# A change to a kernel

A Trainium2 kernel in raw Bass. Each change is traced through the code before it is run; then its result is given, and at the end why.

## The inputs

The reference program's inputs, by name, type and shape:

~~~text
L0_attn_x: float32 [2, 2048, 256]
L0_attn_W_q: float32 [256, 256]
L0_attn_W_k: float32 [256, 256]
L0_attn_W_v: float32 [256, 256]
L0_attn_W_o: float32 [256, 256]
L0_ffn_w_router: float32 [256, 16]
L0_ffn_w_fc: float32 [16, 256, 128]
L0_ffn_w_gate: float32 [16, 256, 128]
L0_ffn_w_proj: float32 [16, 128, 256]
L0_c: float32 [2, 256]
L0_wmod: float32 [256, 1536]
L1_attn_Wq: float32 [256, 256]
L1_attn_Wk: float32 [256, 256]
L1_attn_Wv: float32 [256, 256]
L1_attn_Wo: float32 [256, 256]
L1_ffn_W_qkv: float32 [256, 768]
L1_ffn_b_qkv: float32 [768]
L1_ffn_W_gate: float32 [256, 8]
L1_ffn_b_gate: float32 [8]
L1_ffn_W_experts: float32 [8, 256, 256]
L1_ffn_b_experts: float32 [8, 256]
L1_c: float32 [2, 256]
L1_wmod: float32 [256, 1536]
~~~

## The kernel

This version passes the check below. Parts that the changes do not touch are left out, as marked.

~~~python
from collections import namedtuple
from contextlib import ExitStack
import numpy as np
import concourse.bass as bass
from concourse import mybir
ALU = mybir.AluOpType
ACT = mybir.ActivationFunctionType
AX = mybir.AxisListType
F32 = mybir.dt.float32
BF16 = mybir.dt.bfloat16
F32R = mybir.dt.float32r
I32 = mybir.dt.int32
U32 = mybir.dt.uint32
ds = bass.ds
P = 128
B, T, D = 2, 2048, 256
NH, HD = 16, 16
NT = B * T // P
TPB = T // P
G = 512
TPG = G // P
GPB = T // G
KH = D // P
HG = 4
# ... lines 25 to 34 left out
E0, CAP = 16, 256
SLOTS = E0 * B * CAP
# ... lines 37 to 64 left out
    sb, pb, sem = allocators(ctx, nc, tag)
# ... lines 66 to 108 left out
    sb, pb, sem = allocators(ctx, nc, tag)
# ... lines 110 to 144 left out
    sb, _, sem = allocators(ctx, nc, tag)
# ... lines 146 to 231 left out
        split_store(sync, io, sp, n, 1, q, paired=paired)
# ... lines 233 to 241 left out
        sb, pb, sem = allocators(ctx, nc, "qkv0")
# ... lines 243 to 256 left out
        place = lambda i, slot: (2 * i + slot, i // (GPB // 2), i % (GPB // 2) * 2 + slot)
# ... lines 258 to 503 left out
def softmax_attention(nc, m, io, ai, tag, zero_slots=False, last=False):
    with ExitStack() as ctx:
        sb, pb, sem = allocators(ctx, nc, tag)
        q_sb, k_sb = ai.q, [ai.k[0], sb("k_sb1", [P, PAIRS, T], F32R)]
        v_sb = sb("v_sb", [P, 2, TPB, VROW])
        probs = sb("probs", [P, 2, HG, G])
# ... lines 510 to 563 left out
        def store_end(eng, r):
            out = io.out.rearrange("(t p) d -> p t d", p=P)
            eng.wait_ge(end_added, r + 1)
            tiles = slice(END0 + r * E2, END0 + (r + 1) * E2)
# ... lines 568 to 604 left out
        def _(pool):
# ... lines 606 to 615 left out
            if last:
                pool.wait_ge(rows_set, 4)
                for i in range(B * GPB):
# ... lines 619 to 622 left out
                    for k in range(2):
                        for t in range(TPG):
                            pool.wait_ge(exp_done, (2 * (2 * TPG * i + k * TPG + t) + 4) * HG)
                            nc.gpsimd.indirect_dma_start(
                                out=got[:, k, t], out_offset=None, in_=io.tile_out,
                                in_offset=bass.IndirectOffsetOnAxis(ap=m.get_at[:, b, k, tile + t:tile + t + 1], axis=0),
                                bounds_check=B * ROWS_B - 1, oob_is_err=False).then_inc(got_in, 16)
# ... lines 630 to 652 left out
        def _(pe):
# ... lines 654 to 678 left out
            def values(n, j, u, it, part):
# ... lines 680 to 688 left out
                for h in range(HG):
                    last = nc.tensor.matmul(o_ps[32 * h:32 * h + AUG, cols], v_sb[:, j // GPB % 2, u, h * AUG:(h + 1) * AUG],
                                            probs[:, u % 2, h, cols], start=(u == 0 and part == 0), stop=(u == KT - 1),
                                            skip_group_check=True)
# ... lines 693 to 733 left out
        def _(act):
            def exps(n, j, u, h):
# ... lines 736 to 751 left out
        def _(dve):
# ... lines 753 to 786 left out
            if last:
                gate = m.gates[:, 1, 1, NIT - 1].unsqueeze(1).broadcast_to([P, E2, D])
                dve.wait_ge(moe_added, B * GPB)
                for r in range(2):
                    att, xs = m.att[:, NIT - 1, TPB - (2 - r) * E2:TPB - (1 - r) * E2], m.x[:, END0 + r * E2:END0 + (r + 1) * E2]
                    dve.wait_ge(end_loaded[r], 16)
                    nc.vector.tensor_tensor(att, att, gate, ALU.mult).then_inc(end_scaled, 1)
                    dve.wait_ge(end_scaled, r + 1)
                    nc.vector.tensor_tensor(xs, xs, att, ALU.add).then_inc(end_added, 1)
            dve.wait_ge(slot_taken, NEEDED)
def wo_buffers(ctx, nc, tag, aT_ps, y_ps):
    sb, _, sem = allocators(ctx, nc, tag)
# ... lines 799 to 804 left out
        last = nc.tensor.transpose(wo.aT_ps[:, half, t * P:(t + 1) * P], wo.a[:, t, half * P:(half + 1) * P], m.ident[:])
# ... lines 806 to 810 left out
        for kh in range(KH):
# ... lines 812 to 820 left out
def wo_vector(nc, dve, m, wo, n):
    for pair in range(2):
        dve.wait_ge(wo.y_ready, n * 2 + pair + 1)
        xs = m.x[:, ds(n * TPG + 2 * pair, 2)]
        nc.vector.tensor_tensor(xs, xs, wo.y_ps[:, 2 * pair:2 * pair + 2], ALU.add).then_inc(wo.x_added, 1)
ROUTE_STEPS = 2 + 1 + 1 + 1 + TPG + TPG + 1 + 2
def route_buffers(ctx, nc, tag, E):
    sb, pb, sem = allocators(ctx, nc, tag)
    return named(
        E=E, logits=sb("rt_logits", [P, TPG, E]), mx=sb("rt_mx", [P, TPG]), e=sb("rt_e", [P, TPG, E]),
        tot=sb("rt_tot", [P, TPG]), p=sb("rt_p", [P, TPG, E]), top=sb("rt_top", [P, TPG, 8]),
        idx=sb("rt_idx", [P, TPG, 8], U32), idx_f=sb("rt_idx_f", [P, TPG, 2]), hot=sb("rt_hot", [P, 2, TPG, E]),
        logits_ready=sem("rt_logits_ready"), shifted=sem("rt_shifted"), exp_ready=sem("rt_exp_ready"), step=sem("rt_step"))
def route_scalar(nc, act, rt, n):
    act.wait_ge(rt.shifted, n + 1)
    nc.scalar.activation(rt.e[:], rt.logits[:], ACT.Exp).then_inc(rt.exp_ready, 1)
def route_vector(nc, dve, m, rt, n, logits_ps, bias=None):
    E = rt.E
# ... lines 839 to 844 left out
    wide = lambda a: a.unsqueeze(2).broadcast_to([P, TPG, E])
    dve.wait_ge(rt.logits_ready, n + 1)
# ... lines 847 to 851 left out
    step(nc.vector.reduce_max(rt.mx[:], rt.p[:], AX.X))
    steps_done()
    nc.vector.tensor_tensor(rt.logits[:], rt.p[:], wide(rt.mx[:]), ALU.subtract).then_inc(rt.shifted, 1)
    dve.wait_ge(rt.exp_ready, n + 1)
    step(nc.vector.reduce_sum(rt.tot[:], rt.e[:], AX.X))
    steps_done()
    step(nc.vector.reciprocal(rt.tot[:], rt.tot[:]))
    steps_done()
    step(nc.vector.tensor_tensor(rt.p[:], rt.e[:], wide(rt.tot[:]), ALU.mult))
    steps_done()
    settle(dve, m)
    for t in range(TPG):
        step(nc.vector.max(rt.top[:, t], rt.p[:, t]))
    steps_done()
    settle(dve, m)
    for t in range(TPG):
        step(nc.vector.max_index(rt.idx[:, t], rt.top[:, t], rt.p[:, t]))
    steps_done()
    step(nc.vector.tensor_copy(rt.idx_f[:], rt.idx[:, :, 0:2]))
    steps_done()
    for k in range(2):
        step(nc.vector.tensor_tensor(rt.hot[:, k], wide(rt.idx_f[:, :, k]),
                                     m.iota[:, 0:E].unsqueeze(1).broadcast_to([P, TPG, E]), ALU.is_equal))
    steps_done()
    assert done[0] == ROUTE_STEPS
def finish_layer0(nc, m, io):
    with ExitStack() as ctx:
        sb, pb, sem = allocators(ctx, nc, "post0")
        N, S = B * GPB, 2 * TPB
        w, w_gated, w_router = sb("w", [P, KH, D]), sb("w_gated", [P, B, KH, D]), sb("w_router", [P, KH, E0])
        aT, hT = sb("aT", [P, KH, G]), sb("hT", [P, 2, KH, G])
        stats, mv = sb("stats", [P, 2, TPG, 6]), sb("mv", [P, N, TPG, 2])
        std, rstd = sb("std", [P, N, TPG]), sb("rstd", [P, N, TPG])
        aT_ps, y_ps, zT_ps = pb("aT_ps", [P, KH, G]), pb("y_ps", [P, TPG, D]), pb("zT_ps", [P, KH, G])
        logits_ps = pb("logits_ps", [P, B, 2, TPB, E0])
        upto_ps = [logits_ps[:, b].rearrange("p k t e -> p (k t) e") for b in range(B)]
        probs, logits = sb("probs", [P, TPB, E0]), sb("logits", [P, TPB, E0])
        exps, mx, tot = sb("exps", [P, TPB, E0]), sb("mx", [P, TPB]), sb("tot", [P, TPB])
        top, idx, idx_f = sb("top", [P, TPB, 8]), sb("idx", [P, TPB, 8], U32), sb("idx_f", [P, TPB, 2])
        ones = sb("ones", [P, P], BF16)
        place = sb("place", [P, S, E0])
        pos, base, over, spot = sb("pos", [P, S]), sb("base", [P, S]), sb("over", [P, S]), sb("spot", [P, 2, S])
        put_at = sb("put_at", [P, B, 2, TPB], I32)
        loaded, w_ready, ones_set = sem("loaded"), sem("w_ready"), sem("ones_set")
        a_turned, aT_copied, y_ready, x_added = sem("a_turned"), sem("aT_copied"), sem("y_ready"), sem("x_added")
        stats_done, var_ready, std_ready, rstd_ready = sem("stats_done"), sem("var_ready"), sem("std_ready"), sem("rstd_ready")
# ... lines 898 to 903 stand in the diff
        w_gf, w_pr = sb("w_gf", [P, E0, KH, 2 * HID]), sb("w_pr", [P, E0, D])
        att = sb("att", [P, GPB, TPG, D])
        att_in, w_in = [sem(f"att_in{r}") for r in range(GPB)], sem("w_in")
        slot_hT = sb("slot_hT", [P, 2, KH, CAP])
        act_gate, hid = sb("act_gate", [P, 2, CAP]), sb("hid", [P, 2, CAP])
        y = sb("y", [P, RING, IT, D])
        rT_ps = y_ps[:].rearrange("p (r h) n -> p r h n", r=2)
        gf_ps = zT_ps[:].rearrange("p r (v n) -> p r v n", v=2)
        out_ps = aT_ps[:].rearrange("p r (t n) -> p r t n", t=IT)
        item_loaded, item_stored = [sem(f"item_loaded{r}") for r in range(RING)], [sem(f"item_stored{r}") for r in range(RING)]
        turned, shift_ready, gf_ready, silu_ready, hid_ready = sem("turned"), sem("shift_ready"), sem("gf_ready"), sem("silu_ready"), sem("hid_ready")
# ... lines 915 to 920 stand in the diff
            def load_rows(b, q):
                sync.dma_start(att[:, q], io.att_rows[b, q * G:(q + 1) * G].rearrange("(t p) d -> p t d", p=P)).then_inc(att_in[q], 16)
            sync.dma_start(w[:], io.l0_wo).then_inc(loaded, 16)
            load_rows(0, 0)
            sync.dma_start(w_router[:], io.w_router).then_inc(loaded, 16)
# ... lines 926 to 928 left out
            weights = [(w_gf[:, 0:EH], gate_fc[:, 0:EH]), (w_gf[:, EH:E0], gate_fc[:, EH:E0]), (w_pr[:], io.w_proj.rearrange("e p n -> p e n"))]
# ... lines 930 to 934 left out
            def load(i):
                b, e, r = i // E0, i % E0, i % RING
                if e == 0:
                    sync.wait_ge(rows_put[b], 16 * 2 * TPB)
                sync.dma_start(rows[:, r], tiles(io.slot_rows)[b, e]).then_inc(item_loaded[r], 16)
            for i in range(RING):
# ... lines 941 to 966 stand in the diff
            for kh in range(KH):
                nc.gpsimd.tensor_copy(m.next_wqk_hi[:, kh], m.next_w_qk[:, kh]).then_inc(next_hi, 1)
            for kh in range(KH):
                pool.wait_ge(next_hi, kh + 1)
                nc.gpsimd.tensor_tensor(m.next_wqk_lo[:, kh], m.next_w_qk[:, kh], m.next_wqk_hi[:, kh].bitcast(F32),
                                        ALU.subtract).then_inc(next_lo, 1)
            for r in range(RING):
                pool.wait_ge(item_stored[r], 16 * (E0 // RING))
            for t in range(TPG):
                for k in range(2):
                    nc.gpsimd.indirect_dma_start(
                        out=m.next_got[:, t, k], out_offset=None, in_=io.slot_out[0:SLOTS // B],
                        in_offset=bass.IndirectOffsetOnAxis(ap=m.get_at[:, 0, k, t:t + 1], axis=0),
                        bounds_check=SLOTS // B - 1, oob_is_err=False).then_inc(next_rows, 16)
# ... lines 981 to 983 left out
        def _(pe):
# ... lines 985 to 1000 left out
            def turn_normed(n):
                pe.wait_ge(h_ready, n * KH)
                for t in range(TPG):
                    pe.wait_ge(z_ready, n * TPG + t + 1)
                    for half in range(KH):
                        last = nc.tensor.transpose(zT_ps[:, half, t * P:(t + 1) * P], m.z_all[:, n * TPG + t, half * P:(half + 1) * P], m.ident[:])
                last.then_inc(zT_ready, 1)
            def route(n):
                pe.wait_ge(h_ready, n * KH + KH)
                for t in range(TPG):
                    for kh in range(KH):
# ... lines 1012 to 1025 stand in the diff
                if i >= 2:
                    pe.wait_ge(shift_ready, (i - 1) * KH)
                for t in range(IT):
                    for half in range(KH):
                        last = nc.tensor.transpose(rT_ps[:, i % 2, half, t * P:(t + 1) * P], rows[:, r, t, half * P:(half + 1) * P], m.ident[:])
                last.then_inc(turned, 1)
            def gate_fc(i):
# ... lines 1033 to 1035 left out
                for v in range(2):
                    for kh in range(KH):
                        last = nc.tensor.matmul(gf_ps[:, i % 2, v], w_gf[:, i % E0, kh, v * HID:(v + 1) * HID], slot_hT[:, i % 2, kh],
                                                start=(kh == 0), stop=(kh == KH - 1))
                last.then_inc(gf_ready, 1)
            def project_item(i):
# ... lines 1042 to 1044 left out
                for t in range(IT):
                    last = nc.tensor.matmul(out_ps[:, i % 2, t], hid[:, i % 2, t * P:(t + 1) * P], w_pr[:, i % E0], start=True, stop=True)
# ... lines 1047 to 1050 left out
            turn(0)
            for s in range(N):
                if s + 1 < N:
                    turn(s + 1)
                if s == GPB + 1:
                    route(GPB - 1)
                project(s)
                if s >= 1:
# ... lines 1059 to 1070 stand in the diff
            turn_item(1)
            pe.wait_ge(h_ready, N * KH)
            gate_fc(0)
            for i in range(ITEMS):
                if i + 2 < ITEMS:
                    turn_item(i + 2)
                if i + 1 < ITEMS:
# ... lines 1078 to 1080 left out
        def _(act):
# ... lines 1082 to 1089 left out
            def shift(n):
                act.wait_ge(zT_ready, n + 1)
                if n >= 2:
                    act.wait_ge(logits_ready, n - 1)
# ... lines 1094 to 1113 stand in the diff
                if i >= 2:
                    act.wait_ge(gf_ready, i - 1)
                for half in range(KH):
                    nc.scalar.activation(slot_hT[:, i % 2, half], rT_ps[:, i % 2, half], ACT.Identity, bias=m.modv[:, 0, 2, half, b:b + 1],
# ... lines 1118 to 1126 left out
            for i in range(1, ITEMS):
                if i + 1 < ITEMS:
# ... lines 1129 to 1131 left out
        def _(dve):
            done = [0]
            def step_done(*instructions):
                for ins in instructions:
                    ins.then_inc(step, 1)
                    done[0] += 1
                dve.wait_ge(step, done[0])
            def add(n):
                for pair in range(2):
                    dve.wait_ge(y_ready, n * 2 + pair + 1)
                    xs = m.x[:, n * TPG + 2 * pair:n * TPG + 2 * pair + 2]
                    nc.vector.tensor_tensor(xs, xs, y_ps[:, 2 * pair:2 * pair + 2], ALU.add).then_inc(x_added, 1)
# ... lines 1144 to 1151 left out
            def normalize(n):
                dve.wait_ge(std_ready, n + 1)
                nc.vector.reciprocal(rstd[:, n], std[:, n]).then_inc(rstd_ready, 1)
                dve.wait_ge(rstd_ready, n + 1)
# ... lines 1156 to 1214 stand in the diff
                    dve.wait_ge(out_ready, i - 1)
                nc.vector.tensor_tensor(hid[:, i % 2], act_gate[:, i % 2], gf_ps[:, i % 2, 1], ALU.mult).then_inc(hid_ready, 1)
            def scale(i):
                b, r = i // E0, i % RING
                dve.wait_ge(out_ready, i + 1)
                if i >= RING:
                    dve.wait_ge(item_stored[r], 16 * (i // RING))
                gate = m.gates[:, 0, 1, b].unsqueeze(1).broadcast_to([P, IT, D])
                nc.vector.tensor_tensor(y[:, r], out_ps[:, i % 2], gate, ALU.mult).then_inc(y_scaled, 1)
            hidden(0)
            for i in range(ITEMS):
                if i + 1 < ITEMS:
                    hidden(i + 1)
                scale(i)
def linear_attention(nc, m, io):
    with ExitStack() as ctx:
        sb, pb, sem = allocators(ctx, nc, "lin")
# ... lines 1232 to 1234 left out
        qk_ps = pb("qk_ps", [P, 4, G])
        kv_ps = pb("kv_ps", [P, 2 * D])
        o_ps = pb("o_ps", [P, NHG, P])
# ... lines 1238 to 1273 left out
        def _(pool):
            nc.gpsimd.memset(va[:].rearrange("p r (h c) -> p (r h) c", c=AUG)[:, :, HD:AUG], 1.0).then_inc(ones_set, 1)
            def low_parts(n):
                for half in range(KH):
                    pool.wait_ge(h_hi_ready, n * KH + half + 1)
                    nc.gpsimd.tensor_tensor(h_lo[:, half], ln.hT[:, half], h_hi[:, half].bitcast(F32), ALU.subtract).then_inc(h_lo_ready, 1)
            for tile in range(TPG, NT):
# ... lines 1281 to 1285 left out
                for k in range(2):
                    nc.gpsimd.indirect_dma_start(
                        out=got[:, t, k], out_offset=None, in_=io.slot_out,
                        in_offset=bass.IndirectOffsetOnAxis(ap=m.get_at[:, tile // TPB, k, tile % TPB:tile % TPB + 1], axis=0),
                        bounds_check=SLOTS - 1, oob_is_err=False).then_inc(rows_in[t], 16)
# ... lines 1291 to 1294 left out
        def _(pe):
# ... lines 1296 to 1320 left out
            def values(c, t, part):
                pe.wait_ge(masked_ready, c * 2 + part + 1)
                for g in (part, 2 + part):
                    for h in range(HG):
                        hh = g * HG + h
                        last = nc.tensor.matmul(o_ps[HW * h:HW * h + AUG, g], va[:, t % 2, hh * AUG:(hh + 1) * AUG],
                                                masked[:, t % 2, 2 * part + h // 2, g // 2 * 2 + h % 2], start=False, stop=True,
                                                skip_group_check=True)
# ... lines 1329 to 1412 left out
        def _(act):
# ... lines 1414 to 1423 left out
            def shift_and_split(n, b):
                act.wait_ge(ln.zT_ready, n + 1)
                for half in range(KH):
# ... lines 1427 to 1429 left out
                    nc.scalar.activation(h_hi[:, half], ln.hT[:, half], ACT.Copy).then_inc(h_hi_ready, 1)
# ... lines 1431 to 1460 left out
        def _(dve):
            def add_rows(n, b, tile, k, first=False):
                for t in range(TPG):
# ... lines 1464 to 1470 left out
                    nc.vector.scalar_tensor_tensor(x, got[:, t, k], p, x, ALU.mult, ALU.add).then_inc(row_added, 1)
            def relu(halves, n, first):
                for i, a in enumerate(halves):
                    dve.wait_ge(qk_ready, n * 4 + first + i + 1)
                    nc.vector.tensor_scalar(qkT[:, a], qk_ps[:, a], 0.0, EPS_LIN, ALU.max, ALU.add).then_inc(qk_copied, 1)
            def divide(n, t):
# ... lines 1477 to 1479 left out
                nc.vector.tensor_scalar(den[:], heads[:, :, HD], EPS_LIN, None, ALU.add).then_inc(den_step, 1)
                dve.wait_ge(den_step, c * 2 + 1)
                nc.vector.reciprocal(den[:], den[:]).then_inc(den_step, 1)
# ... lines 1483 to 1485 left out
                nc.vector.tensor_tensor(wo.a[:, t].rearrange("p (h c) -> p h c", c=HD), heads[:, :, 0:HD],
                                        den[:].unsqueeze(2).broadcast_to([P, NH, HD]), ALU.mult).then_inc(wo.a_ready, 1)
            def group(b, q, last_one=False):
                n = group_of(b, q)
                b_next, tile = next_group(b, q)
                for t in range(TPG):
                    c = n * TPG + t
                    dve.wait_ge(s_ready, c + 1)
                    for part in range(2):
                        banks = slice(2 * part, 2 * part + 2)
                        nc.vector.tensor_tensor(masked[:, t % 2, banks].rearrange("p r e n -> p (r e) n"),
                                                qk_ps[:, banks].rearrange("p r (e n) -> p (r e) n", n=P),
                                                m.triu[:].unsqueeze(1).broadcast_to([P, NHH, P]), ALU.mult).then_inc(masked_ready, 1)
# ... lines 1499 to 1502 left out
                    nc.vector.tensor_tensor(kv_new[:].rearrange("p a (h c) -> p a h c", c=AUG),
                                            st_ps.rearrange("p (a h c) -> p a h c", a=2, c=AUG),
                                            head_of[:].unsqueeze(1).unsqueeze(3).broadcast_to([P, 2, NHH, AUG]),
                                            ALU.mult).then_inc(st_masked, 1)
# ... lines 1507 to 1509 left out
                    nc.vector.tensor_tensor(state, state, kv_new[:].rearrange("p a (h c) -> p a h c", c=AUG), ALU.add).then_inc(st_added, 1)
# ... lines 1511 to 1530 left out
            for b in range(B):
                for kh in range(KH):
                    nc.vector.tensor_tensor(wo.w_gated[:, b, kh], wo.w[:, kh], m.gates[:, 1, 0, b], ALU.mult).then_inc(wo.w_ready, 1)
# ... lines 1534 to 1538 left out
                    group(b, q)
            group(B - 1, GPB - 1, last_one=True)
            dve.wait_ge(wo.x_added, B * GPB * 2)
TILES, ITEM = 40, 2
# ... lines 1543 to 1549 stand in the diff
        N, S = B * GPB, 2 * TPB
        w_qkv, b_qk, b_v = sb("w_qkv", [P, KH, 3 * D]), sb("b_qk", [P, 4]), sb("b_v", [P, D])
        w_gate, b_gate = sb("w_gate", [P, KH, E1]), sb("b_gate", [P, E1])
        w_exp = sb("w_exp", [P, KH, E1 * D])
        bias, ones_r = sb("bias", [BROWS, E1 * D], F32R), sb("ones_r", [BROWS, P], F32R)
        stats, mv = sb("stats", [P, 2, TPG, 6]), sb("mv", [P, N, TPG, 2])
        std, rstd = sb("std", [P, N, TPG]), sb("rstd", [P, N, TPG])
        z_all = sb("z_all", [P, NT, D])
        b_raw = z_all[0:BROWS, NT - 2 * TPG:NT].rearrange("p t d -> p (t d)")
        bias_set, bias_loaded, bias_hi, bias_lo = sem("bias_set"), sem("bias_loaded"), sem("bias_hi"), sem("bias_lo")
        hT = sb("hT", [P, 2, KH, G])
        parts = sb("parts", [P, 2, 4, NPART, G], F32R)
        va = sb("va", [P, TPG, NH * AUG])
        zT_ps, qk_ps, v_ps = pb("zT_ps", [P, KH, G]), pb("qk_ps", [P, 4, G]), pb("v_ps", [P, TPG, D])
        logits_ps = zT_ps[:, 0, 0:TPG * E1].rearrange("p (t e) -> p t e", e=E1)
        stats_done, var_ready, std_ready, rstd_ready = sem("stats_done"), sem("var_ready"), sem("std_ready"), sem("rstd_ready")
        z_ready, zT_ready, h_ready = sem("z_ready"), sem("zT_ready"), sem("h_ready")
# ... lines 1567 to 1570 left out
        logits, lowered, exps, probs = sb("logits", [P, TPB, E1]), sb("lowered", [P, TPB, E1]), sb("exps", [P, TPB, E1]), sb("probs", [P, TPB, E1])
        mx, tot = sb("mx", [P, TPB]), sb("tot", [P, TPB])
        top, idx, idx_f = sb("top", [P, TPB, 8]), sb("idx", [P, TPB, 8], U32), sb("idx_f", [P, TPB, 2])
        hot, ones = sb("hot", [P, B, S + 1, E1], BF16), sb("ones", [P, P], BF16)
        steps, tile_no, up_to = sb("steps", [P, STEPS_E]), sb("tile_no", [P, TILES]), sb("up_to", [P, E1, E1])
        over, cum, place = sb("over", [P, E1, STEPS_E]), sb("cum", [P, E1, E1]), sb("place", [P, S, E1])
        n_tiles, end, first = sb("n_tiles", [P, E1]), sb("end", [P, E1]), sb("first", [P, E1])
        spot = sb("spot", [P, S])
        past, which_f, which = sb("past", [1, TILES, E1 - 1]), sb("which_f", [1, TILES]), sb("which", [1, B, TILES], I32)
        counts_ps = [v_ps[:, 0:2].rearrange("p t d -> p (t d)"), zT_ps[:, 1]]
        upto_ps = [c[:, 0:(S + 1) * E1].rearrange("p (s e) -> p s e", e=E1) for c in counts_ps]
        logits_ready, logits_taken, lowered_ready, exp_ready = sem("logits_ready"), sem("logits_taken"), sem("lowered_ready"), sem("exp_ready")
        chosen_ready, counted, count_read, step = sem("chosen_ready"), sem("counted"), sem("count_read"), sem("step")
        put_ready, which_ready, rows_put = sem("put_ready"), sem("which_ready"), [sem(f"rows_put{b}") for b in range(B)]
        ITEMS, RING = B * ITEMS_B, 4
# ... lines 1586 to 1591 left out
        item_loaded, item_stored = [sem(f"item_loaded{r}") for r in range(RING)], [sem(f"item_stored{r}") for r in range(RING)]
        turned, shift_ready, out_ready, y_copied = sem("turned"), sem("shift_ready"), sem("out_ready"), sem("y_copied")
        by_item = lambda dram: dram.rearrange("(i t p) d -> i p t d", t=ITEM, p=P)
# ... lines 1595 to 1597 left out
        def _(sync):
# ... lines 1599 to 1601 left out
            for row in (0, BROWS // 2):
# ... lines 1603 to 1609 left out
            for n in range(N):
# ... lines 1611 to 1621 left out
            def load(i):
                if i % ITEMS_B == 0:
                    sync.wait_ge(rows_put[i // ITEMS_B], 16 * S)
                sync.dma_start(rows[:, i % RING], by_item(io.slot_rows)[i]).then_inc(item_loaded[i % RING], 16)
            for r in range(2):
# ... lines 1627 to 1639 stand in the diff
        @block.gpsimd
        def _(pool):
            nc.gpsimd.memset(va[:].rearrange("p t (h c) -> p (t h) c", c=AUG)[:, :, HD:AUG], 1.0).then_inc(ones_set, 1)
            nc.gpsimd.memset(ones[:], 1.0).then_inc(ones_set, 1)
            nc.gpsimd.memset(hot[:, :, S], 0.0).then_inc(ones_set, 1)
# ... lines 1645 to 1649 left out
            for b in range(B):
                pool.wait_ge(put_ready, b + 1)
                pool.wait_ge(z_ready, (b + 1) * TPB)
                for k in range(2):
                    for t in range(TPB):
                        nc.gpsimd.indirect_dma_start(
                            out=io.slot_rows, out_offset=bass.IndirectOffsetOnAxis(ap=m.get_at[:, b, k, t:t + 1], axis=0),
                            in_=z_all[:, b * TPB + t], in_offset=None,
                            bounds_check=B * ROWS_B - 1, oob_is_err=False).then_inc(rows_put[b], 16)
            for b in range(B):
                pool.wait_ge(rows_put[b], 16 * S)
        @block.tensor
        def _(pe):
            def turn_normed(n):
# ... lines 1664 to 1666 left out
                for t in range(TPG):
                    pe.wait_ge(z_ready, n * TPG + t + 1)
# ... lines 1669 to 1671 left out
            def gate(n):
# ... lines 1673 to 1677 left out
                last.then_inc(logits_ready, 1)
# ... lines 1679 to 1686 left out
            def project_values(n):
                if n > 0:
                    pe.wait_ge(v_copied, n * 2)
                for pair in value_pairs(n):
                    if n == GPB and pair == 0:
                        pe.wait_ge(count_read, 1)
# ... lines 1693 to 1697 left out
            def count(b):
                pe.wait_ge(chosen_ready, 2 * b + 2)
                if b == 0:
                    pe.wait_ge(v_copied, GPB * 2)
                else:
                    pe.wait_ge(h_ready, N * KH)
                out, hots = upto_ps[b], hot[:, b]
                nc.tensor.matmul(counts_ps[b][:, 0:(S + 1) * E1], m.triu_b[:], hots.rearrange("p s e -> p (s e)"), start=True, stop=False, skip_group_check=True)
                for s in range(S):
                    last = nc.tensor.matmul(out[:, s + 1:S + 1], ones[:], hots[:, s:s + 1].broadcast_to([P, S - s, E1]),
                                            start=False, stop=(s == S - 1), skip_group_check=True)
                last.then_inc(counted, 1)
            def turn_item(i):
                pe.wait_ge(item_loaded[i % RING], 16 * (i // RING + 1))
                if i >= 2:
                    pe.wait_ge(shift_ready, (i - 1) * KH)
                elif i == 0:
                    pe.wait_ge(logits_taken, N)
                else:
                    pe.wait_ge(count_read, B)
# ... lines 1718 to 1720 left out
                last.then_inc(turned, 1)
            def product(i):
# ... lines 1723 to 1725 left out
                if i == 0:
# ... lines 1727 to 1729 left out
                    pe.wait_ge(v_copied, N * 2)
# ... lines 1731 to 1733 left out
                if i >= 2:
                    pe.wait_ge(y_copied, i - 1)
# ... lines 1736 to 1769 left out
        def _(act):
# ... lines 1771 to 1780 left out
            def exponents(b):
                act.wait_ge(lowered_ready, b + 1)
                nc.scalar.activation(exps[:], lowered[:], ACT.Exp).then_inc(exp_ready, 1)
# ... lines 1784 to 1830 left out
        def _(dve):
            done = [0]
            def step_done(*instructions):
                for ins in instructions:
                    ins.then_inc(step, 1)
                    done[0] += 1
                dve.wait_ge(step, done[0])
# ... lines 1838 to 1856 left out
            wide = lambda a: a.unsqueeze(2).broadcast_to([P, TPB, E1])
# ... lines 1858 to 1861 left out
            def choose(b):
                dve.wait_ge(exp_ready, b + 1)
                step_done(nc.vector.reduce_sum(tot[:], exps[:], AX.X))
                step_done(nc.vector.reciprocal(tot[:], tot[:]))
                step_done(nc.vector.tensor_tensor(probs[:], exps[:], wide(tot[:]), ALU.mult))
                settle(dve, m)
                step_done(*[nc.vector.max(top[:, t], probs[:, t]) for t in range(TPB)])
                settle(dve, m)
                step_done(*[nc.vector.max_index(idx[:, t], top[:, t], probs[:, t]) for t in range(TPB)])
                step_done(nc.vector.tensor_copy(m.top_p[:, b], top[:, :, 0:2].rearrange("p t k -> p k t")),
                          nc.vector.tensor_copy(idx_f[:], idx[:, :, 0:2]))
                for k in range(2):
                    nc.vector.tensor_tensor(hot[:, b, k * TPB:(k + 1) * TPB], wide(idx_f[:, :, k]),
                                            m.iota[:, 0:E1].unsqueeze(1).broadcast_to([P, TPB, E1]), ALU.is_equal).then_inc(chosen_ready, 1)
                dve.wait_ge(chosen_ready, 2 * b + 2)
            def positions(b):
                upto, hots = upto_ps[b], hot[:, b, 0:S]
                dve.wait_ge(counted, b + 1)
                step_done(nc.vector.tensor_tensor(over[:], upto[:, S].unsqueeze(2).broadcast_to([P, E1, STEPS_E]),
                                                  steps[:].unsqueeze(1).broadcast_to([P, E1, STEPS_E]), ALU.is_gt))
                step_done(nc.vector.reduce_sum(n_tiles[:], over[:], AX.X))
                step_done(nc.vector.tensor_tensor(cum[:], n_tiles[:].unsqueeze(1).broadcast_to([P, E1, E1]), up_to[:], ALU.mult))
                step_done(nc.vector.reduce_sum(end[:], cum[:], AX.X))
                step_done(nc.vector.tensor_tensor(first[:], end[:], n_tiles[:], ALU.subtract))
                step_done(nc.vector.tensor_scalar(first[:], first[:], float(P), float(b * ROWS_B - 1), ALU.mult, ALU.add))
                nc.vector.tensor_tensor(place[:], upto[:, 0:S], first[:].unsqueeze(1).broadcast_to([P, S, E1]), ALU.add).then_inc(count_read, 1)
                dve.wait_ge(count_read, b + 1)
                step_done(nc.vector.tensor_tensor(place[:], place[:], hots, ALU.mult))
                step_done(nc.vector.reduce_sum(spot[:], place[:], AX.X))
                nc.vector.tensor_copy(m.get_at[:, b].rearrange("p k t -> p (k t)"), spot[:]).then_inc(put_ready, 1)
# ... lines 1892 to 1949 left out
    sb, _, sem = allocators(ctx, nc, "all")
# ... lines 1951 to 1954 left out
    m.triu, m.triu_b = sb("triu", [P, P]), sb("triu_b", [P, P], BF16)
    m.iota, m.eps = sb("iota", [P, E0]), sb("eps", [P, 1])
    m.modv = sb("modv", [P, 2, 4, KH, B])
    m.gates = sb("gates", [P, 2, 2, B, D])
    m.top_p = sb("top_p", [P, B, 2, TPB])
    m.get_at = sb("get_at", [P, B, 2, TPB], I32)
    m.chosen = sb("chosen", [P, B, 2, TPB, E0], BF16)
# ... lines 1962 to 1968 left out
def build_program(nc, tensors, out):
    dram = lambda name, shape, dt=F32: nc.dram_tensor(name, shape, dt).ap()
    io = named(out=out, **tensors,
# ... lines 1972 to 1976 left out
               slot_rows=dram("slot_rows", [B * ROWS_B, D]), slot_out=dram("slot_out", [SLOTS, D]),
               tile_out=dram("tile_out", [B * ROWS_B, D]))
# ... lines 1979 to 1986 left out
            m.z_all, m.next_wqk_hi, m.next_wqk_lo = sb("z_all", [P, NT, D]), sb("wqk_hi", [P, KH, 2 * D], F32R), sb("wqk_lo", [P, KH, 2 * D], F32R)
# ... lines 1988 to 2000 left out
    pos = np.arange(T, dtype=np.float32)[None, :]
# ... lines 2002 to 2030 left out
        "iota": np.tile(np.arange(E0, dtype=np.float32), (P, 1)),
# ... lines 2032 to 2047 left out
~~~

## The check

Each version is built for the chip and then run in the instruction-level simulator with its race detector on. The run must end, and the outputs must be finite and agree with the reference within bounds. A version can fail by a data race, a semaphore race, a deadlock, NaN or inf, wrong values, a read of memory that it has not written, or a refusal by the build. The simulator fills memory that was never written with NaN and refuses most reads of bytes that still belong to an earlier tile.

## Change 1, to the kernel above

~~~diff
--- before.py
+++ after.py
@@ -898,6 +898,7 @@
         z_ready, zT_ready, h_ready, logits_ready = sem("z_ready"), sem("zT_ready"), sem("h_ready"), sem("logits_ready")
         shifted, exp_ready, chosen_ready, counted, count_read = sem("shifted"), sem("exp_ready"), sem("chosen_ready"), sem("counted"), sem("count_read")
         step, put_ready, rows_put = sem("step"), sem("put_ready"), [sem(f"rows_put{b}") for b in range(B)]
+        idx_zeroed = sem("idx_zeroed")
         ITEMS, RING, IT = B * E0, 4, CAP // P
         rows = sb("rows", [P, RING, IT, D])
         EH = E0 // 2
@@ -915,6 +916,8 @@
         out_ready, y_scaled = sem("out_ready"), sem("y_scaled")
         next_loaded, next_hi, next_lo, next_rows = sem("next_loaded"), sem("next_hi"), sem("next_lo"), sem("next_rows")
         tiles = lambda dram: dram[0:SLOTS].rearrange("(b e t p) d -> b e p t d", b=B, e=E0, p=P)
+        tiles_of = lambda n: slice(n % GPB * TPG, (n % GPB + 1) * TPG)
+        LATE = (GPB - 1) * TPG
         block = ctx.enter_context(nc.Block())
         @block.sync
         def _(sync):
@@ -941,26 +944,37 @@
                 load(i)
             sync.dma_start(m.next_w_qk, io.l1_wqk).then_inc(next_loaded, 16)
             sync.dma_start(m.next_w_v, io.l1_wv).then_inc(next_loaded, 16)
-            for i in range(ITEMS):
-                b, e, r = i // E0, i % E0, i % RING
+            def store(i):
                 sync.wait_ge(y_scaled, i + 1)
-                sync.dma_start(tiles(io.slot_out)[b, e], y[:, r]).then_inc(item_stored[r], 16)
+                sync.dma_start(tiles(io.slot_out)[i // E0, i % E0], y[:, i % RING]).then_inc(item_stored[i % RING], 16)
+            for i in range(ITEMS + 2):
                 if i + RING < ITEMS:
+                    sync.wait_ge(turned, i + 1)
                     load(i + RING)
+                if i >= 2:
+                    store(i - 2)
             for r in range(RING):
                 sync.wait_ge(item_stored[r], 16 * (ITEMS // RING))
             sync.wait_ge(next_loaded, 32)
         @block.gpsimd
         def _(pool):
             nc.gpsimd.memset(ones[:], 1.0).then_inc(ones_set, 1)
-            for b in range(B):
-                pool.wait_ge(put_ready, 2 * b + 2)
-                for k in range(2):
-                    for t in range(TPB):
-                        nc.gpsimd.indirect_dma_start(
-                            out=io.slot_rows, out_offset=bass.IndirectOffsetOnAxis(ap=put_at[:, b, k, t:t + 1], axis=0),
-                            in_=m.z_all[:, b * TPB + t], in_offset=None,
-                            bounds_check=SLOTS - 1, oob_is_err=False).then_inc(rows_put[b], 16)
+            def put(b, s0, s1):
+                for k, t in [divmod(s, TPB) for s in range(s0, s1)]:
+                    nc.gpsimd.indirect_dma_start(
+                        out=io.slot_rows, out_offset=bass.IndirectOffsetOnAxis(ap=put_at[:, b, k, t:t + 1], axis=0),
+                        in_=m.z_all[:, b * TPB + t], in_offset=None,
+                        bounds_check=SLOTS - 1, oob_is_err=False).then_inc(rows_put[b], 16)
+            for q in range(GPB - 1):
+                pool.wait_ge(put_ready, 2 * q + 2)
+                pool.wait_ge(z_ready, (q + 1) * TPG)
+                put(0, q * TPG, (q + 1) * TPG)
+            pool.wait_ge(put_ready, 2 * GPB)
+            pool.wait_ge(z_ready, TPB)
+            put(0, LATE, S)
+            pool.wait_ge(put_ready, 2 * GPB + 2)
+            pool.wait_ge(z_ready, NT)
+            put(1, 0, S)
             for b in range(B):
                 pool.wait_ge(rows_put[b], 16 * 2 * TPB)
             pool.wait_ge(next_loaded, 32)
@@ -1012,14 +1026,17 @@
                         last = nc.tensor.matmul(logits_ps[:, n // GPB, 0, n % GPB * TPG + t], hT[:, n % 2, kh, t * P:(t + 1) * P], w_router[:, kh],
                                                 start=(kh == 0), stop=(kh == KH - 1))
                 last.then_inc(logits_ready, 1)
-            def count(b):
-                pe.wait_ge(chosen_ready, 2 * b + 2)
+            def count(b, s0, s1):
                 hot = m.chosen[:, b].rearrange("p k t e -> p (k t) e")
-                last = nc.tensor.matmul(upto_ps[b], m.triu_b[:], hot, start=True, stop=False, skip_group_check=True)
-                for s in range(S - 1):
-                    last = nc.tensor.matmul(upto_ps[b][:, s + 1:S], ones[:], hot[:, s:s + 1].broadcast_to([P, S - 1 - s, E0]),
-                                            start=False, stop=(s == S - 2), skip_group_check=True)
+                last = nc.tensor.matmul(upto_ps[b][:, s0:s1], m.triu_b[:], hot[:, s0:s1], start=True, stop=False, skip_group_check=True)
+                for s in range(s1 - 1):
+                    to = max(s + 1, s0)
+                    last = nc.tensor.matmul(upto_ps[b][:, to:s1], ones[:], hot[:, s:s + 1].broadcast_to([P, s1 - to, E0]),
+                                            start=False, stop=(s == s1 - 2), skip_group_check=True)
                 last.then_inc(counted, 1)
+            def count_firsts(q):
+                pe.wait_ge(chosen_ready, 2 * q + 2)
+                count(0, q * TPG, (q + 1) * TPG)
             def turn_item(i):
                 r = i % RING
                 pe.wait_ge(item_loaded[r], 16 * (i // RING + 1))
@@ -1059,12 +1076,16 @@
                     turn_normed(s - 1)
                 if s >= 2 and s != GPB + 1:
                     route(s - 2)
+                if 3 <= s <= GPB + 1:
+                    count_firsts(s - 3)
                 if s == GPB + 2:
-                    count(0)
+                    pe.wait_ge(chosen_ready, 2 * GPB)
+                    count(0, LATE, S)
+            route(N - 2)
             turn_normed(N - 1)
-            route(N - 2)
             route(N - 1)
-            count(1)
+            pe.wait_ge(chosen_ready, 2 * B * GPB)
+            count(1, 0, S)
             pe.wait_ge(x_added, N * 2)
             pe.wait_ge(w_in, 48)
             turn_item(0)
@@ -1094,20 +1115,24 @@
                 for half in range(KH):
                     nc.scalar.activation(hT[:, n % 2, half], zT_ps[:, half], ACT.Identity, bias=m.modv[:, 0, 2, half, n // GPB:n // GPB + 1],
                                          scale=m.modv[:, 0, 3, half, n // GPB:n // GPB + 1]).then_inc(h_ready, 1)
-            def exponents(b):
-                act.wait_ge(shifted, b + 1)
-                nc.scalar.activation(exps[:], logits[:], ACT.Exp).then_inc(exp_ready, 1)
+            def exponents(n):
+                ts = tiles_of(n)
+                act.wait_ge(shifted, n + 1)
+                nc.scalar.activation(exps[:, ts], logits[:, ts], ACT.Exp).then_inc(exp_ready, 1)
             copy_turned(0)
             for s in range(N):
                 if s == GPB + 1:
-                    exponents(0)
+                    exponents(GPB - 1)
                 if s + 1 < N:
                     copy_turned(s + 1)
                 if s >= 1:
                     shift(s - 1)
                 root(s)
+                if s >= 2 and s != GPB + 1:
+                    exponents(s - 2)
+            exponents(N - 2)
             shift(N - 1)
-            exponents(1)
+            exponents(N - 1)
             def shift_item(i):
                 b = i // E0
                 act.wait_ge(turned, i + 1)
@@ -1156,59 +1181,69 @@
                 for t in range(TPG):
                     nc.vector.tensor_scalar(m.z_all[:, n * TPG + t], m.x[:, n * TPG + t], mv[:, n, t, 0:1], rstd[:, n, t:t + 1],
                                             ALU.subtract, ALU.mult).then_inc(z_ready, 1)
-            wide = lambda a: a.unsqueeze(2).broadcast_to([P, TPB, E0])
-            def shift_logits(b):
-                dve.wait_ge(logits_ready, (b + 1) * GPB)
-                step_done(nc.vector.tensor_copy(probs[:], logits_ps[:, b, 0]))
-                step_done(nc.vector.reduce_max(mx[:], probs[:], AX.X))
-                nc.vector.tensor_tensor(logits[:], probs[:], wide(mx[:]), ALU.subtract).then_inc(shifted, 1)
-            def choose(b):
-                dve.wait_ge(exp_ready, b + 1)
-                step_done(nc.vector.reduce_sum(tot[:], exps[:], AX.X))
-                step_done(nc.vector.reciprocal(tot[:], tot[:]))
-                step_done(nc.vector.tensor_tensor(probs[:], exps[:], wide(tot[:]), ALU.mult))
+            wide = lambda a: a.unsqueeze(2).broadcast_to([P, TPG, E0])
+            def shift_logits(n):
+                b, ts = n // GPB, tiles_of(n)
+                dve.wait_ge(logits_ready, n + 1)
+                step_done(nc.vector.tensor_copy(probs[:, ts], logits_ps[:, b, 0, ts]))
+                step_done(nc.vector.reduce_max(mx[:, ts], probs[:, ts], AX.X))
+                nc.vector.tensor_tensor(logits[:, ts], probs[:, ts], wide(mx[:, ts]), ALU.subtract).then_inc(shifted, 1)
+            def choose(n):
+                b, ts = n // GPB, tiles_of(n)
+                dve.wait_ge(exp_ready, n + 1)
+                step_done(nc.vector.reduce_sum(tot[:, ts], exps[:, ts], AX.X))
+                step_done(nc.vector.reciprocal(tot[:, ts], tot[:, ts]))
+                step_done(nc.vector.tensor_tensor(probs[:, ts], exps[:, ts], wide(tot[:, ts]), ALU.mult))
                 settle(dve, m)
-                step_done(*[nc.vector.max(top[:, t], probs[:, t]) for t in range(TPB)])
+                step_done(*[nc.vector.max(top[:, t], probs[:, t]) for t in range(ts.start, ts.stop)])
                 settle(dve, m)
-                step_done(*[nc.vector.max_index(idx[:, t], top[:, t], probs[:, t]) for t in range(TPB)])
-                step_done(nc.vector.tensor_copy(m.top_p[:, b], top[:, :, 0:2].rearrange("p t k -> p k t")),
-                          nc.vector.tensor_copy(idx_f[:], idx[:, :, 0:2]))
+                step_done(*[nc.vector.max_index(idx[:, t], top[:, t], probs[:, t]) for t in range(ts.start, ts.stop)])
+                step_done(nc.vector.tensor_copy(m.top_p[:, b, :, ts], top[:, ts, 0:2].rearrange("p t k -> p k t")),
+                          nc.vector.tensor_copy(idx_f[:, ts], idx[:, ts, 0:2]))
                 for k in range(2):
-                    nc.vector.tensor_tensor(m.chosen[:, b, k], wide(idx_f[:, :, k]), m.iota[:].unsqueeze(1).broadcast_to([P, TPB, E0]),
+                    nc.vector.tensor_tensor(m.chosen[:, b, k, ts], wide(idx_f[:, ts, k]), m.iota[:].unsqueeze(1).broadcast_to([P, TPG, E0]),
                                             ALU.is_equal).then_inc(chosen_ready, 1)
-                dve.wait_ge(chosen_ready, 2 * b + 2)
-            def positions(b):
+                dve.wait_ge(chosen_ready, 2 * n + 2)
+            def positions(i, b, s0, s1):
+                at = slice(s0, s1)
                 hot = m.chosen[:, b].rearrange("p k t e -> p (k t) e")
-                dve.wait_ge(counted, b + 1)
-                nc.vector.tensor_tensor(place[:], upto_ps[b], hot, ALU.mult).then_inc(count_read, 1)
-                dve.wait_ge(count_read, b + 1)
-                step_done(nc.vector.tensor_scalar(base[:].rearrange("p (k t) -> p k t", k=2), idx_f[:].rearrange("p t k -> p k t"),
+                dve.wait_ge(counted, i + 1)
+                nc.vector.tensor_tensor(place[:, at], upto_ps[b][:, at], hot[:, at], ALU.mult).then_inc(count_read, 1)
+                dve.wait_ge(count_read, i + 1)
+                step_done(nc.vector.reduce_sum(pos[:, at], place[:, at], AX.X),
+                          nc.vector.tensor_scalar(base[:].rearrange("p (k t) -> p k t", k=2), idx_f[:].rearrange("p t k -> p k t"),
                                                   float(CAP), float(b * E0 * CAP - 1), ALU.mult, ALU.add))
-                step_done(nc.vector.reduce_sum(pos[:], place[:], AX.X))
-                step_done(nc.vector.tensor_scalar(over[:], pos[:], float(CAP), float(2 * SLOTS), ALU.is_gt, ALU.mult))
-                step_done(nc.vector.tensor_tensor(over[:], over[:], base[:], ALU.add),
-                          nc.vector.tensor_scalar(spot[:, 1], pos[:], float(CAP), None, ALU.min))
-                step_done(nc.vector.tensor_tensor(spot[:, 0], over[:], pos[:], ALU.add),
-                          nc.vector.tensor_tensor(spot[:, 1], spot[:, 1], base[:], ALU.add))
-                nc.vector.tensor_copy(put_at[:, b].rearrange("p k t -> p (k t)"), spot[:, 0]).then_inc(put_ready, 1)
-                nc.vector.tensor_copy(m.get_at[:, b].rearrange("p k t -> p (k t)"), spot[:, 1]).then_inc(put_ready, 1)
-                dve.wait_ge(put_ready, 2 * b + 2)
+                step_done(nc.vector.tensor_scalar(over[:, at], pos[:, at], float(CAP), float(2 * SLOTS), ALU.is_gt, ALU.mult),
+                          nc.vector.tensor_scalar(spot[:, 1, at], pos[:, at], float(CAP), None, ALU.min))
+                step_done(nc.vector.tensor_tensor(over[:, at], over[:, at], base[:, at], ALU.add))
+                step_done(nc.vector.tensor_tensor(spot[:, 0, at], over[:, at], pos[:, at], ALU.add),
+                          nc.vector.tensor_tensor(spot[:, 1, at], spot[:, 1, at], base[:, at], ALU.add))
+                nc.vector.tensor_copy(put_at[:, b].rearrange("p k t -> p (k t)")[:, at], spot[:, 0, at]).then_inc(put_ready, 1)
+                nc.vector.tensor_copy(m.get_at[:, b].rearrange("p k t -> p (k t)")[:, at], spot[:, 1, at]).then_inc(put_ready, 1)
+                dve.wait_ge(put_ready, 2 * i + 2)
             dve.wait_ge(loaded, 32)
             for b in range(B):
                 for kh in range(KH):
                     nc.vector.tensor_tensor(w_gated[:, b, kh], w[:, kh], m.gates[:, 0, 0, b], ALU.mult).then_inc(w_ready, 1)
+            nc.vector.memset(idx_f[:], 0.0).then_inc(idx_zeroed, 1)
+            dve.wait_ge(idx_zeroed, 1)
             for n in range(N):
                 if n == GPB + 1:
-                    shift_logits(0)
+                    shift_logits(GPB - 1)
                 add(n)
+                if n >= 2 and n != GPB + 1:
+                    shift_logits(n - 2)
                 normalize(n)
-                if n == GPB + 1:
-                    choose(0)
+                if n >= 2:
+                    choose(GPB - 1 if n == GPB + 1 else n - 2)
+                if 3 <= n <= GPB + 1:
+                    positions(n - 3, 0, (n - 3) * TPG, (n - 2) * TPG)
                 if n == GPB + 2:
-                    positions(0)
-            shift_logits(1)
-            choose(1)
-            positions(1)
+                    positions(GPB - 1, 0, LATE, S)
+            for n in (N - 2, N - 1):
+                shift_logits(n)
+                choose(n)
+            positions(GPB, 1, 0, S)
             def hidden(i):
                 dve.wait_ge(silu_ready, i + 1)
                 if i >= 2:
@@ -1543,7 +1578,7 @@
 ITEMS_B = TILES // ITEM
 ROWS_B = TILES * P
 STEPS_E = 2 * TPB
-BROWS = 64
+BROWS = 128
 def project_layer1_ffn(nc, m, io, ai):
     with ExitStack() as ctx:
         sb, pb, sem = allocators(ctx, nc, "ffn1")
@@ -1627,13 +1662,18 @@
                 sync.wait_ge(stored[r], N // 2 * 16 * 4 * NPART)
             for i in range(RING):
                 load(i)
+            def store(i):
+                sync.wait_ge(y_copied, i + 1)
+                sync.dma_start(by_item(io.tile_out)[i], y[:, i % RING]).then_inc(item_stored[i % RING], 16)
             for i in range(ITEMS):
                 if i == ITEMS_B + RING:
                     store_shift(sync, io, ai, 0, 0)
-                sync.wait_ge(y_copied, i + 1)
-                sync.dma_start(by_item(io.tile_out)[i], y[:, i % RING]).then_inc(item_stored[i % RING], 16)
                 if i + RING < ITEMS:
+                    sync.wait_ge(turned, i + 1)
                     load(i + RING)
+                if i > 0:
+                    store(i - 1)
+            store(ITEMS - 1)
             for r in range(RING):
                 sync.wait_ge(item_stored[r], 16 * (ITEMS // RING))
             sync.wait_ge(v_stored, N * 16 * NHG)
~~~

### Trace

1. Hunks in order.
- `idx_zeroed` semaphore; `tiles_of`, and `LATE` = 3*4 = 12.
- Sync queue: loads of `rows` now wait on `turned`, and stores lag by two.
- Pool: scatters of batch 0 are split by group, through `put(b, s0, s1)`.
- PE: `count(b, s0, s1)` on slot ranges of `upto_ps[b]`, plus `count_firsts`, and `route(N - 2)` moves before `turn_normed(N - 1)`.
- ACT: `exponents(n)` per group.
- DVE: `shift_logits`, `choose` and `positions` by slices of `probs, logits, exps, mx, tot, top, idx, idx_f`; a memset of `idx_f`.
- ffn1: `BROWS` 64 to 128; loads gated by `turned`, stores lag by one.

2. Sync ring of finish_layer0. Trip i=0 waits `turned` >= 1, then loads item 4 into slot 0, whose only reader shown is the transpose of item 0. Trip 2 loads item 6 and stores item 0. Trip 27 loads item 31. Trips 32 and 33 store items 30 and 31. Does `scale(4)` starve? It needs `item_stored[0]` >= 16, from store(0) in trip 2, which needs `turned` >= 3. PE issues `turn_item(2)` in its trip 0. No cycle appears.

3. ffn1 ring. Trip i loads item i+4 after `turned` >= i+1 and stores item i-1; `store(ITEMS - 1)` closes the set. Item 0 is stored in trip 1, after `turned` >= 2. Every item is stored once. The `y` and `rows` slots remain i % 4.

4. `BROWS` = 128. `bias` and `ones_r` have 128 partitions, which is legal, and their free bytes do not grow. `b_raw` takes `z_all[0:128, 24:32]`. The rows become 0 and 64. The code that clears and splits `bias` is left out, so nothing more can be claimed about it.

5. Count arithmetic. S=32, with slot = k*16 + t. `count_firsts(0)` covers slots 0:4, then 4:8, 8:12, and finally 12:32. For (4, 8): the triangle product starts columns 4:8. s=0..3 add `hot[s]` into 4:8, s=4 into 5:8, and s=6 into 7:8 with stop. These are the right prefix sums. `start=True` clears bits and no data, as the Trainium skill's page "PSUM — Partial Sum Buffer" states, and PE closes one group before starting the next. Earlier results in the bank survive.

6. Do the counts overwrite logits not yet read? Count q writes slots 4q:4q+4, the place of group q's logits. It waits for `chosen_ready` >= 2q+2, and `choose(q)` follows the finished `tensor_copy` of those logits. The bytes are safe. For (12, 32), logits 12:16 were copied by `shift_logits(3)`, and `chosen_ready` >= 8 follows it.

7. Banks are a separate matter. `logits_ps[:, 0]` holds 2*16*16*4 = 2048 bytes, exactly one bank. At s=4 PE issues `route(2)`, then `count_firsts(1)`, which waits for `chosen_ready` >= 4. DVE reached 4 at n=3. At n=4 DVE runs `shift_logits(2)` and reads slots 8:12 as soon as `logits_ready` is 3. PE may be writing slots 4:8 of the same bank then, and no wait stands between the two. The old code waited for all four groups before its copy. The PSUM page calls such a pair a collision even at different addresses. This is a real ordering gap at bank level; the bytes themselves are disjoint.

8. Semaphore flow. DVE n=5 begins with `shift_logits(3)`, needing `logits_ready` 4 from `route(3)`, which PE issues at s=5 before `project(5)`. ACT begins s=5 with `exponents(3)`. At n=4, `choose(2)` needs ACT's `exponents(2)` at the end of s=4, after `root(4)`, whose input precedes `choose(2)` on DVE. At the tail, `route(6)` needs `h_ready` 14 from `shift(6)` and is issued before `turn_normed(7)`; ACT's `exponents(6)` then precedes `shift(7)`. The printed waits contain no cycle.

9. `put` thresholds. The positions calls number 0,1,2 for the firsts, 3 for the late part and 4 for batch 1. `put_ready` reaches 2, 4, 6, 8, 10, and Pool waits for 2q+2, 2*4 and 2*4+2. Total scatters for batch 0 are 4+4+4+20 = 32, so `rows_put[0]` reaches 512 = 16*2*16. The first scatter after q=0 reads `put_at[:, 0, 0, 0:4]`, written by positions(0). These counts agree.

10. Who holds `idx_f` when `positions` reads it? The buffer is `[P, TPB, 2]`, one copy with no batch dimension. `choose(n)` writes `idx_f[:, ts]` with ts from `tiles_of(n)`, which uses n % GPB. `positions` forms `base` from all of `idx_f[:]`.
- n=3: `choose(1)` writes 4:8; positions(0) uses slots 0:4. Tiles 8:16 hold zero from the memset, so the full read is initialised.
- n=5: `choose(3)` writes 12:16, and positions(2) uses slots 8:12. All of that is batch 0.
- n=6: `choose(GPB - 1 if n == GPB + 1 else n - 2)` gives `choose(4)`, and `tiles_of(4)` = slice(0, 4). It writes batch 1's choices over tiles 0:4. Only then does `positions(GPB - 1, 0, LATE, S)` run.

11. Are the overwritten tiles used by that call? Range 12:32 includes slots 16:32, k=1 and t=0..15. Slots 16:20 take `base` from `idx_f[:, 0:4, 1]`, now the second choices of batch 1's tokens. Meanwhile `place` multiplies by `m.chosen[:, 0]`, still batch 0, so `pos` counts under the right expert while `base` names another. The k=0 entries were consumed at n=3, but no earlier call consumed the k=1 entries of tiles 0:4.

12. Consequence: `put_at[:, 0, 1, 0:4]` and `get_at[:, 0, 1, 0:4]` become e'*256 + pos - 1 with a wrong e' for most of 512 tokens. Such a row lies in another expert's slots. It may overwrite a rightful token's row, and the right probability in `m.top_p` then weights a wrong expert's output. The rows lie within batch 0's range, so no bounds failure arises. The waits order `choose(4)` before the read, so DVE itself has no race here.

13. Batch 1 at the end: `choose(6)` and `choose(7)` finish before `positions(GPB, 1, 0, S)`, and nothing later rewrites `idx_f`. That batch gets its own indices. `probs` and `exps` slices of batch 1 reuse tiles 0:4 only after `choose(0)` has consumed them, so no similar loss arises there.

14. Weighing. The stale-batch `base` occurs on every schedule and spoils the k=1 slots of most of 512 tokens of batch 0. The unguarded bank sharing of step 7 is the rival: a detector that works by whole bank would stop on it earlier. Its bytes are disjoint, and its overlap depends on timing. The forecast is wrong values first, with a race report as the second possibility.

Verdict before the run: it gives wrong values (chance of passing: 4 in 100).

### Result

The version failed with a data race.

~~~text
PsumBankConflict: PSUM bank conflict (core 0): DVE READ(post0_logits_ps) and the earlier PE WRITE(post0_logits_ps) both use PSUM bank 6, partitions 0-31, and nothing orders them: the earlier instruction is PE instruction #8556 and engine DVE is only synchronized with PE instructions through #8552.
Prior Instruction I-21460 :  PE Matmult out=[dt.float32@post0_logits_ps_set+48:[[1024, 128], [1, 16]]] in=[dt.bfloat16@all_chosen_set+32:[[1024, 128], [1, 16]], dt.bfloat16@post0_ones_set:[[128, 128], [1, 128]]] start_tensor_calc=False stop_tensor_calc=True tile_size=(128, 128) tile_position=(0, 0)  update:S[post0_counted]++1
Current Instruction I-22689 : DVE TensorCopy wait:S[post0_logits_ready]>=2 out=[dt.float32@post0_probs_set+64:[[256, 128], [1, 64]]] in=[dt.float32@post0_logits_ps_set+64:[[1024, 128], [1, 64]]]  update:S[post0_step]++1
~~~

## Trying a fix

Step 7's gap, one trip earlier: `+48` is slot 3, `count_firsts(0)`'s last write (#8556); `+64`, 64 wide, is `shift_logits(1)`. `logits_ready>=2` proves nothing past #8552. PE must await both DVE readers, in `route` and counts alike. Steps 10 to 12's stale `idx_f` also needs reordering.

~~~diff
--- before.py
+++ after.py
@@ -1022,4 +1022,7 @@
             def route(n):
                 pe.wait_ge(h_ready, n * KH + KH)
+                pe.wait_ge(shifted, n)
+                if 2 <= n < GPB:
+                    pe.wait_ge(count_read, n - 1)
                 for t in range(TPG):
                     for kh in range(KH):
@@ -1037,4 +1040,5 @@
             def count_firsts(q):
                 pe.wait_ge(chosen_ready, 2 * q + 2)
+                pe.wait_ge(shifted, q + 2)
                 count(0, q * TPG, (q + 1) * TPG)
             def turn_item(i):
@@ -1081,4 +1085,5 @@
                 if s == GPB + 2:
                     pe.wait_ge(chosen_ready, 2 * GPB)
+                    pe.wait_ge(count_read, GPB - 1)
                     count(0, LATE, S)
             route(N - 2)
@@ -1235,10 +1240,10 @@
                     shift_logits(n - 2)
                 normalize(n)
+                if n == GPB + 2:
+                    positions(GPB - 1, 0, LATE, S)
                 if n >= 2:
                     choose(GPB - 1 if n == GPB + 1 else n - 2)
                 if 3 <= n <= GPB + 1:
                     positions(n - 3, 0, (n - 3) * TPG, (n - 2) * TPG)
-                if n == GPB + 2:
-                    positions(GPB - 1, 0, LATE, S)
             for n in (N - 2, N - 1):
                 shift_logits(n)
~~~

Each PE write into a logits bank now follows the DVE reads before it: `shifted` covers the logits copy, `count_read` the count read, including `route(6)` against `shift_logits(5)`. `positions(GPB - 1, 0, LATE, S)` reads `idx_f` before `choose(4)` rewrites it. The new waits could deadlock, but each awaited DVE step needs only PE work issued earlier. The left-out bodies and the unseen `BROWS` code remain the main risk, so a pass is likely. Chance of passing: 86 in 100.

The patched version passed the check.

The run confirms that the added waits satisfy the check; the patched version was not run on a chip. The patch cures the fault: each PE write into a logits bank now waits for the earlier DVE reads. It gives up overlap of a count with the next group's logits copy, and makes `choose(4)` wait behind the late positions. The `idx_f` reorder follows from the code, but no run tested it alone.

## Why change 1 failed

The deciding rule is in the Trainium skill's page "PSUM — Partial Sum Buffer", and the check applies it: engines must be kept apart by bank × quadrant, whatever the bytes. Before the change, the copy waited for all four routes of its batch, and the count for choices made after that copy.

On a chip an overlap raises `PSUM_COLLISION` and mostly gives colliding readers wrong data. Whether these two overlap in time was not run.

The trace in hindsight. Step 7 found the mechanism one trip late. Step 14 then demoted it: "Its bytes are disjoint, and its overlap depends on timing". The check needs neither shared bytes nor actual overlap: accesses by two engines to one bank and quadrant that nothing orders are enough. The reported pair comes at trip 3, while the `idx_f` fault begins at n=6.

Step 6 is right that the bytes are safe, but steps 6 and 7 miss more pairs. No printed wait holds `route(2)` or `count_firsts(1)` behind the read of slots 0:4 of `upto_ps[0]` in `positions(0)`, since `choose(1)` comes first. In batch 1's bank, moving `route(6)` ahead of `turn_normed(7)` left it unordered against `shift_logits(5)`.

Steps 10 to 12 stand by the code, though not run to values. The patched version lacks this fault: it calls `positions(3, 0, LATE, S)` before `choose(4)`.

To carry over. When one whole-batch pass over a PSUM bank is split into groups, list the accesses of each engine to that bank and quadrant, and find the waits that order every pair from two engines. An unordered pair from two engines in one bank and quadrant ranks as a race even with disjoint bytes, ahead of wrong values that appear later.
